# A change to a kernel

A Trainium2 kernel in raw Bass. Each change is traced through the code before it is run; then its result is given, and at the end why.

## The inputs

From the reference program:

~~~python
kernel_name = 'mk_prb_d1_jaxref_r4_8a2246'
~~~

The reference program's inputs, by name, type and shape:

~~~text
L0_attn_x: float32 [8, 1024, 256]
L0_attn_Wq: float32 [256, 256]
L0_attn_bq: float32 [256]
L0_attn_Wk: float32 [256, 256]
L0_attn_bk: float32 [256]
L0_attn_Wv: float32 [256, 256]
L0_attn_bv: float32 [256]
L0_attn_Wo: float32 [256, 256]
L0_attn_bo: float32 [256]
L0_attn_head_gates: float32 [16]
L0_attn_rel_bias: float32 [255, 16]
L0_ffn_k0: bool [512, 1024]
L0_ffn_k1: bool [1024, 1024]
L0_ffn_k2: bool [1024, 256]
L0_ffn_s0: float32 []
L0_ffn_s1: float32 []
L0_ffn_s2: float32 []
~~~

## The kernel

This version passes the check below. Parts that the changes do not touch are left out, as marked.

~~~python
from contextlib import ExitStack
import concourse.bass as bass
from concourse import mybir
F32 = mybir.dt.float32
BF16 = mybir.dt.bfloat16
U8 = mybir.dt.uint8
ALU = mybir.AluOpType
ACT = mybir.ActivationFunctionType
P = 128
H, D = 16, 16
TOPK = 32
MAXPOS = 128
# ... lines 13 to 15 left out
HQ = 4
PD = 32
# ... lines 18 to 21 left out
    def hold(eng, sem, value):
        eng.wait_ge(sem, value)
        if not isinstance(value, int):
            eng.sem_inc(tick, 1)
    return hold
def attention_ffn_kernel(nc, x, Wq, bq, Wk, bk, Wv, bv, Wo, bo, gates, rel, k0, k1, k2, s0, s1, s2, out):
    B, T, C = x.shape
    F0, F1 = k0.shape[1], k1.shape[1]
    KB = T // P
    NCH = B * 2
    CH = T // 2
    CT = CH // P
    CK = C // P
    QUADS = H // HQ
    TILES = KB * HQ
    BW = BAND * P
    FV = T // 2 + 2 * P
    assert CK == 2 and H * D == C and F0 == 1024 and F1 == 1024
    fvec = nc.dram_tensor("fvec", [H, FV], F32).ap()
# ... lines 41 to 47 stand in the diff
    nc.disable_value_cache = True
    with ExitStack() as whole:
        def tensors(ctx):
# ... lines 51 to 53 left out
        sb, _, _ = tensors(whole)
        ident = sb("ident", [P, P])
        flip = sb("flip", [P, P], BF16)
        woT = sb("woT", [P, QUADS, C])
        w0 = sb("w0", [P, CK, F0], BF16)
        w1 = sb("w1", [P, F0 // P, F1], BF16)
        w2 = sb("w2", [P, F1 // P, C], BF16)
        scales = sb("scales", [P, 3])
        with ExitStack() as early:
            sbe, _, _ = tensors(early)
            wT = sbe("wT", [P, 3, CK, C])
# ... lines 65 to 73 left out
def setup(nc, makers, g):
    sb, psum, sem = makers
    x, Wq, bq, Wk, bk, Wv, bv, Wo, bo = (g[n] for n in ("x", "Wq", "bq", "Wk", "bk", "Wv", "bv", "Wo", "bo"))
    gates, rel, k0, k1, k2, s0, s1, s2 = (g[n] for n in ("gates", "rel", "k0", "k1", "k2", "s0", "s1", "s2"))
    ident, flip, woT, wT, w0, w1, w2 = (g[n] for n in ("ident", "flip", "woT", "wT", "w0", "w1", "w2"))
    bqk, bvB, boB, scales = (g[n] for n in ("bqk", "bvB", "boB", "scales"))
    fvec, toep, far_q, block_of_key = (g[n] for n in ("fvec", "toep", "far_q", "block_of_key"))
    C, T, KB, CK, QUADS, BW, FV = (g[n] for n in ("C", "T", "KB", "CK", "QUADS", "BW", "FV"))
# ... lines 82 to 101 left out
    ps_o = psum("ps_o", [P, QUADS, C])
# ... lines 103 to 117 left out
    with nc.Block() as block:
        @block.sync
        def _(sp):
# ... lines 121 to 148 left out
            sp.dma_start(block_of_key, onehot[:, :, :].rearrange("r b c -> r (b c)")).then_inc(far_out, 16)
            for s in range(3):
                sp.wait_ge(far_done, s + 1)
                sp.dma_start(far_q[s], f_wide[:, :, :, :].rearrange("r h i c -> r h (i c)")).then_inc(far_out, 16)
            sp.wait_ge(far_out, 64)
            sp.wait_ge(band_out, 16 * (H // 4))
# ... lines 155 to 225 left out
        def _(pe):
            pe.wait_ge(loaded, LOADS)
            pe.wait_ge(ident_done, 1)
            for w in range(3):
                for kk in range(CK):
                    for o in range(CK):
                        last = pe.transpose(ps_w[:, w, kk, o * P:(o + 1) * P],
                                            w_nat[:, w, o, kk * P:(kk + 1) * P], ident[:, :])
            last.then_inc(turned, 1)
            pe.wait_ge(wo_ready, CK)
            for q in range(QUADS):
                for o in range(CK):
                    last = pe.transpose(ps_o[:, q, o * P:(o + 1) * P],
                                        wo_pad[:, o, q * HQ:(q + 1) * HQ, :].rearrange("p h d -> p (h d)"),
                                        ident[:, :])
            last.then_inc(turned, 1)
        @block.scalar
        def _(act):
            act.wait_ge(turned, 1)
            for w in range(3):
                act.activation(wT[:, w, :, :], ps_w[:, w, :, :], ACT.Copy)
            act.wait_ge(turned, 2)
            for q in range(QUADS):
                act.activation(woT[:, q, :], ps_o[:, q, :], ACT.Copy)
# ... lines 250 to 256 stand in the diff
    xt = sb("xt", [P, CT, C])
    xbo = sb("xbo", [P, CT, C])
    xn = sb("xn", [P, CT, C])
    stats = sb("stats", [P, CT, 6])
    mv = sb("mv", [P, CT, 2])
    var = sb("var", [P, CT])
    std = sb("std", [P, CT])
    rstd = sb("rstd", [P, CT])
    newt = sb("newt", [P, CT])
    xnT = sb("xnT", [P, CK, CH])
# ... lines 267 to 273 stand in the diff
    x_in = sem("x_in")
    x_used = sem("x_used")
    var_ready = sem("var_ready")
# ... lines 277 to 280 left out
    xbo_ready = sem("xbo_ready")
# ... lines 282 to 291 left out
    hold = holder(sem("tick"))
    DVE_STEPS = CT + CT + 5 + 1
    def chunks(eng, body):
        body(0, True, False)
        with eng.Fori(1, NCH - 1) as c:
            body(c, False, False)
        body(NCH - 1, False, True)
    with nc.Block() as block:
        @block.sync
        def _(sp):
            def load_x(c):
# ... lines 303 to 309 stand in the diff
                    sp.wait_ge(x_used, 2 * (c + 1))
                    load_x(c + 1)
                for n in range(NP):
                    sp.wait_ge(parts_ready, c * NP + n + 1)
                    if n < CK:
                        dst = x_parts[c // 2].rearrange("p k s (h t) -> h k p s t", h=2)[c % 2, n]
                    else:
                        dst = (q_parts if n < 2 * CK else k_parts)[c // 2].rearrange(
# ... lines 318 to 324 stand in the diff
            for n in range(2):
                sp.wait_ge(parts_out[n], 16 * NCH * NP // 2)
            sp.wait_ge(v_out, 16 * NCH)
# ... lines 328 to 340 stand in the diff
                    if n < CK:
                        hold(pool, xnT_ready, CK * c + n + 1)
                        src = xnT[:, n, :]
# ... lines 344 to 349 left out
                    for s in range(3):
                        pool.tensor_copy(dst[:, s, :], src).then_inc(parts_ready if s == 2 else pool_step, 1)
                        if s < 2:
                            pool.wait_ge(pool_step, 2 * s + 1)
                            pool.tensor_tensor(left[:, s, :], src, dst[:, s, :], ALU.subtract)\
                                .then_inc(pool_step, 1)
                            src = left[:, s, :]
# ... lines 357 to 365 left out
        def _(dve):
            def norm(c):
# ... lines 368 to 377 left out
                dve.reciprocal(rstd[:, :], std[:, :]).then_inc(dve_step, 1)
                hold(dve, dve_step, base + 2 * CT + 1)
                dve.tensor_tensor(newt[:, :], rstd[:, :], rstd[:, :], ALU.mult).then_inc(dve_step, 1)
                hold(dve, dve_step, base + 2 * CT + 2)
                dve.tensor_tensor(newt[:, :], newt[:, :], var[:, :], ALU.mult).then_inc(dve_step, 1)
                hold(dve, dve_step, base + 2 * CT + 3)
                dve.tensor_scalar(newt[:, :], newt[:, :], -0.5, 1.5, ALU.mult, ALU.add).then_inc(dve_step, 1)
                hold(dve, dve_step, base + 2 * CT + 4)
                dve.tensor_tensor(rstd[:, :], rstd[:, :], newt[:, :], ALU.mult).then_inc(dve_step, 1)
                hold(dve, dve_step, base + 2 * CT + 5)
                for t in range(CT):
                    last = dve.tensor_scalar(xn[:, t, :], xt[:, t, :], mv[:, t, 0:1], rstd[:, t:t + 1],
                                             ALU.subtract, ALU.mult)
                    if t == CT - 1:
                        last.then_inc(xn_ready, 1)
                hold(dve, xn_ready, c + 1)
                dve.sem_inc(x_used, 1)
                dve.sem_inc(dve_step, 1)
            def body(c, first, last):
                if not first:
# ... lines 398 to 404 stand in the diff
                if not last:
# ... lines 406 to 412 stand in the diff
            def root(c):
                act.wait_ge(var_ready, c + 1)
                act.activation(std[:, :], var[:, :], ACT.Sqrt).then_inc(std_ready, 1)
            def body(c, first, last):
# ... lines 417 to 419 left out
                for kk in range(CK):
                    act.activation(xnT[:, kk, :], ps_x[:, kk, :], ACT.Copy).then_inc(xnT_ready, 1)
                for u in range(QK):
# ... lines 423 to 426 left out
                    act.activation(piece[:, u % 2, :], ps_wide[:, u % 2, :], ACT.Identity,
                                   bias=bqk[:, w, m:m + 1], scale=D ** -0.5 if w == 0 else 1.0)\
# ... lines 429 to 434 left out
        def _(pe):
            def body(c, first, last):
# ... lines 437 to 445 left out
                def wide(u, k, lhs, rhs):
                    if not (first and u < 2):
                        pe.wait_ge(wide_taken, c * QK + u - 1)
                    for n in range(k):
                        mm = pe.matmul(ps_wide[:, u % 2, :], lhs(n), rhs(n), start=(n == 0), stop=(n == k - 1))
                    mm.then_inc(wide_ready, 1)
                def slim(u, k, lhs, rhs):
                    if not (first and u < 2):
                        pe.wait_ge(slim_taken, c * CT + u - 1)
                    for n in range(k):
                        mm = pe.matmul(ps_slim[:, u % 2, 0:C], lhs(n), rhs(n), start=(n == 0), stop=(n == k - 1))
                    mm.then_inc(slim_ready, 1)
# ... lines 458 to 460 left out
                for t in range(CT):
                    slim(t, CK, lambda n: xnT[:, n, t * P:(t + 1) * P], lambda n: wT[:, 2, n, :])
            chunks(pe, body)
def attend(nc, makers, g):
# ... lines 465 to 472 stand in the diff
    FT = T // QUADS
# ... lines 474 to 487 stand in the diff
    rest = sb("rest", [P, 8 + 3 * CHUNKS])
    eighth = sb("eighth", [P, CHUNKS])
    unseen = sb("unseen", [P, 2])
    hides = sb("hides", [P, 2])
    hidden_sb = sb("hidden_sb", [1, 4])
    ones = sb("ones", [P, 1])
    e_sb = sb("e_sb", [P, 4, T])
    pT = sb("pT", [P, 2, HQ, KB, P])
    top = sb("top", [P, 4, TOPK])
    neg_max = sb("neg_max", [P, 4])
    den = sb("den", [P, 2, HQ])
    rden = sb("rden", [P, 2, HQ])
    rwide = sb("rwide", [P, HQ, PD])
    orT = sb("orT", [P, 2, P])
    attnT = sb("attnT", [P, 2, P])
    y = sb("y", [P, 2, C])
    acc = sb("acc", [P, 2, KB, C])
    ps_s = psum("ps_s", [P, 2, T])
# ... lines 506 to 512 stand in the diff
    h1 = sb("h1", [P, MT, 3, FT], BF16)
    hf = sb("hf", [P, 2, 2, FT])
# ... lines 515 to 518 left out
    ffn_taken = sem("ffn_taken")
    split_step = sem("split_step")
# ... lines 521 to 526 stand in the diff
    s_ready = sem("s_ready")
    s_taken = sem("s_taken")
# ... lines 529 to 532 left out
    hidden_ready = sem("hidden_ready")
    hidden_in = sem("hidden_in")
    ones_ready = sem("ones_ready")
    max_ready = sem("max_ready")
    neg_ready = sem("neg_ready")
    e_ready = sem("e_ready")
    p_ready = sem("p_ready")
    p_turned = sem("p_turned")
    pT_ready = sem("pT_ready")
    rden_ready = sem("rden_ready")
    rwide_ready = sem("rwide_ready")
    pv_ready = sem("pv_ready")
    pv_taken = sem("pv_taken")
    attn_ready = sem("attn_ready")
    y_ready = sem("y_ready")
    y_taken = sem("y_taken")
# ... lines 549 to 567 stand in the diff
        with eng.Fori(1, NQ) as q:
            for i in range(TILES):
                body(q, i, False)
        if lag:
            for i in range(lag):
                body(NQ, i, False)
    with nc.Block() as block:
        @block.sync
        def _(sp):
            def load_qk(b, hq, slot):
                h = HQ * hq
                for r, (a, c) in enumerate(PAIRS):
                    for dst, src, s in ((q_sb, q_parts, a), (k_sb, k_parts, c)):
                        sp.dma_start(dst[D * r:D * (r + 1), slot, :, :],
                                     src[b, s, h * D:(h + HQ) * D, :].rearrange("(j d) t -> d j t", d=D))\
                          .then_inc(qk_in, 16)
                sp.dma_start(q_sb[QROWS:K_ROWS, slot, :, :],
                             far_q[:, :, h:h + HQ, :].rearrange("s r j t -> (s r) j t")).then_inc(qk_in, 16)
            def load_band(hq):
                sp.dma_start(band[:, :, :, :].rearrange("p j s c -> p j (s c)"),
                             toep[HQ * hq:HQ * (hq + 1)].rearrange("h p c -> p h c")).then_inc(band_in, 16)
# ... lines 589 to 596 stand in the diff
            def store_acc(n, b, slot):
                hold(sp, acc_y, KB * (n + 1))
                hold(sp, acc_f, n + 1)
                sp.dma_start(out[b].rearrange("(t p) e -> p t e", p=P), acc[:, slot, :, :]).then_inc(out_sent, 16)
                hold(sp, out_sent, 16 * (n + 1))
            load_band(0)
            for s in range(3):
                sp.dma_start(k_sb[QROWS + KB * s:QROWS + KB * (s + 1), :, :, :].rearrange("r a j t -> r (a j) t"),
                             block_of_key.unsqueeze(1).broadcast_to([KB, 2 * HQ, T])).then_inc(once_in, 16)
            load_qk(0, 0, 0)
            load_xp(0, 0)
            load_v(0, 0)
            load_acc(0, 0)
            def quad(hq, b, new_heads, last_of_heads):
                n = hq * B + b
                first, last = hq == 0 and new_heads, hq == QUADS - 1 and last_of_heads
                nb, nh, slot = (0, hq + 1, B % 2) if last_of_heads else (b + 1, hq, (b + 1) % 2)
                if not first:
                    hold(sp, s_ready, n * TILES)
                    if new_heads:
                        load_band(hq)
                if not last:
                    hold(sp, qk_in, QK_IN * (n + 1))
# ... lines 620 to 628 stand in the diff
                    load_acc(nb, slot)
            for hq in range(QUADS):
                quad(hq, 0, True, False)
                with sp.Fori(1, B - 1) as b:
                    quad(hq, b, False, False)
                quad(hq, B - 1, False, True)
            store_acc(NQ - 1, B - 1, (NQ - 1) % 2)
        @block.tensor
        def _(pe):
            def scores(q, i):
                qi, j, slot = i // HQ, i % HQ, q % 2
                t = q * TILES + i
                ps = ps_s[:, i % 2, :]
                near = range(max(qi - 3, 0), min(qi + 2, KB))
                for half in range(2):
                    blocks = [k for k in near if k // 4 == half]
                    mm = pe.matmul(ps[:, half * 512:(half + 1) * 512],
# ... lines 646 to 648 left out
                    for s in range(3 if blocks else 0):
                        c = (blocks[0] - qi + 3) * P
                        w = len(blocks) * P
# ... lines 652 to 681 stand in the diff
                for half in range(2):
                    if not (isinstance(t, int) and t == 0):
                        pe.wait_ge(pT_ready, 2 * t - 1 + half)
                    for k in range(4 * half, 4 * half + 4):
                        tr = pe.transpose(ps_t[:, half, (k % 4) * P:(k % 4 + 1) * P],
                                          e_sb[:, i % 4, k * P:(k + 1) * P], ident[:, :])
                    tr.then_inc(p_turned, 1)
            def body(q, i, first):
                t = q * TILES + i
                over = isinstance(q, int) and q == NQ
                if not over:
                    if i == 0:
                        if first:
# ... lines 695 to 705 stand in the diff
                if not (first and i < 3) and not (over and i >= 3):
# ... lines 707 to 752 stand in the diff
                    if unit == HU:
                        act.wait_ge(h_ready, q * HU + HU)
                    elif unit >= 2:
                        act.wait_ge(h_ready, q * HU + unit - 1)
                    elif not first:
                        act.wait_ge(*((h_ready, q * HU - 1), (acc_f, q))[unit])
                    layer = 2 if unit == HU else unit // (MT // 2)
                    ins = act.activation(hf[:, hf_slot(unit), :, :], ps_f[:, :, :],
                                         ACT.Identity if layer == 2 else ACT.Relu,
                                         scale=scales[:, layer:layer + 1])
                    if unit < HU:
                        u = unit % (MT // 2)
# ... lines 765 to 781 stand in the diff
                        act.wait_ge(pv_ready, q * KB + (i - 12) // HQ + 1)
                    for half in range(2):
# ... lines 784 to 807 stand in the diff
            def body(q, i, first):
                t = q * TILES + i
                over = isinstance(q, int) and q == NQ
                if not over:
                    hold(pool, max_ready, t + 1)
                    if not (first and i < 4):
# ... lines 814 to 844 stand in the diff
                    hold(pool, ffn_taken, q * UNITS + unit + 1)
                    src = hf[:, hf_slot(unit), :, :]
                    if unit < HU:
                        u = unit % (MT // 2)
                        parts = [(h0, h1)[unit // (MT // 2)][:, 2 * u:2 * u + 2, s, :] for s in range(3)]
                        pool.tensor_tensor(parts[1], src, parts[0], ALU.subtract)
                        pool.tensor_tensor(src, src, parts[0], ALU.subtract).then_inc(split_step, 1)
                        pool.wait_ge(split_step, 1)
# ... lines 853 to 862 stand in the diff
            def part_of(s, c):
                n = (T // 4 - c + CHUNKS - 1) // CHUNKS
# ... lines 865 to 867 left out
            def exact(i):
                s, tp, w = s_sb[:, i % 4, :], top[:, i % 4, :], work[:, :]
# ... lines 870 to 877 left out
            def body(q, i, first):
                t = q * TILES + i
# ... lines 880 to 886 stand in the diff
                        if c is not None:
                            ins = dve.max(ranks(i, 1, 8)[:, :, c], part_of(s_sb[:, i % 4, :], c))
                            if c == 3 and picks:
# ... lines 890 to 897 stand in the diff
                    deep = cand[:, (i - 1) % 4, 0:8]
                    dve.wait_ge(cand_ready, 1)
# ... lines 900 to 904 left out
                    if over:
# ... lines 906 to 920 left out
                if masks:
                    hold(dve, hidden_in, t - 1)
                    hidden = dve.value_load(hidden_sb[0:1, (i - 2) % 4:(i - 2) % 4 + 1].bitcast(mybir.dt.int32))
                    with dve.If(hidden != 0):
                        exact(i - 2)
                    hold(dve, e_ready, t - 1)
                    e, s = e_sb[:, (i - 2) % 4, :], s_sb[:, (i - 2) % 4, :]
                    mp, j = ((i - 2) // HQ) % 2, (i - 2) % HQ
                    dve.scalar_tensor_tensor(out=e, in0=s, scalar=top[:, (i - 2) % 4, TOPK - 1:TOPK], in1=e,
                                             op0=ALU.is_ge, op1=ALU.mult, accum_out=den[:, mp, j:j + 1])\
                       .then_inc(p_ready, 1)
                if picks:
                    dve.wait_ge(top_step, CHAIN + 2)
# ... lines 934 to 946 stand in the diff
def kernel(**inputs):
    import numpy as _np
# ... lines 949 to 953 left out
    for name in _INS:
# ... lines 955 to 957 left out
        args.append(nc.dram_tensor(f"in_{name}_dram", a.shape, _mybir.dt.from_np(a.dtype), kind="ExternalInput").ap())
    out = nc.dram_tensor("out_0_dram", inputs["L0_attn_x"].shape, F32, kind="ExternalOutput").ap()
# ... lines 960 to 962 left out
~~~

## The check

Each version is built for the chip and then run in the instruction-level simulator with its race detector on. The run must end, and the outputs must be finite and agree with the reference within bounds. A version can fail by a data race, a semaphore race, a deadlock, NaN or inf, wrong values, a read of memory that it has not written, or a refusal by the build. The simulator fills memory that was never written with NaN and refuses most reads of bytes that still belong to an earlier tile. The race detector takes semaphore waits and drains, with what follows from them, as order. Queue order serves between TensorE's matmuls and transposes, except in the row-tile case below; on another engine it does not order a compute instruction's write after an earlier compute instruction's read, whatever the distance. It also counts as data races, when nothing orders them, two engines on one PSUM bank and 32-partition quadrant, reads included; two matmuls from different row tiles of one tiling mode into one bank and quadrant; and two Pool instructions in which different Q7 cores both read or both write the same 16 partitions, the cores being counted from each operand's start partition. A wait on an engine's compute instruction covers its earlier compute instructions. Most reads of SBUF or PSUM bytes last written under another tensor's name are refused, padding included.

## Change 1, to the kernel above

~~~diff
--- before.py
+++ after.py
@@ -41,7 +41,7 @@
     toep = nc.dram_tensor("toep", [H, P, 3 * BW], BF16).ap()
     q_parts = nc.dram_tensor("q_parts", [B, 3, C, T], BF16).ap()
     k_parts = nc.dram_tensor("k_parts", [B, 3, C, T], BF16).ap()
-    v_pad = nc.dram_tensor("v_pad", [B, P, H, KB, PD], F32).ap()
+    v_all = nc.dram_tensor("v_all", [B, P, H, KB, D], F32).ap()
     far_q = nc.dram_tensor("far_q", [3, KB, H, T], BF16).ap()
     block_of_key = nc.dram_tensor("block_of_key", [KB, T], BF16).ap()
     x_parts = nc.dram_tensor("x_parts", [B, P, CK, 3, T], BF16).ap()
@@ -250,7 +250,7 @@
 def project(nc, makers, g):
     sb, psum, sem = makers
     x, out, ident, wT, bqk, bvB, boB = (g[n] for n in ("x", "out", "ident", "wT", "bqk", "bvB", "boB"))
-    x_parts, q_parts, k_parts, v_pad = (g[n] for n in ("x_parts", "q_parts", "k_parts", "v_pad"))
+    x_parts, q_parts, k_parts, v_all = (g[n] for n in ("x_parts", "q_parts", "k_parts", "v_all"))
     C, CK, CT, CH, NCH = (g[n] for n in ("C", "CK", "CT", "CH", "NCH"))
     QK = 2 * CK
     NP = CK + QK
@@ -267,7 +267,7 @@
     piece = sb("piece", [P, 2, CH])
     part = sb("part", [P, 2, 3, CH], BF16)
     left = sb("left", [P, 2, CH])
-    vt = sb("vt", [P, H, CT, PD])
+    vt = sb("vt", [P, H, CT, D])
     ps_x = psum("ps_x", [P, CK, CH])
     ps_wide = psum("ps_wide", [P, 2, CH])
     ps_slim = psum("ps_slim", [P, 2, 512])
@@ -303,7 +303,7 @@
                 sp.dma_start(xt[:, :, :], x[c // 2].rearrange("(h t p) e -> h p t e", p=P, h=2)[c % 2])\
                   .then_inc(x_in, 16)
             def body(c, first, last):
-                sp.wait_ge(xbo_ready, c + 2)
+                sp.wait_ge(xbo_ready, c + 1)
                 sp.dma_start(out[c // 2].rearrange("(h t p) e -> h p t e", p=P, h=2)[c % 2], xbo[:, :, :])\
                   .then_inc(res_out, 16)
                 if not last:
@@ -318,7 +318,7 @@
                             "s (m p) (h t) -> h m p s t", p=P, h=2)[c % 2, n % CK]
                     sp.dma_start(dst, part[:, n % 2, :, :]).then_inc(parts_out[n % 2], 16)
                 sp.wait_ge(slim_taken, (c + 1) * CT)
-                sp.dma_start(v_pad[c // 2].rearrange("p h (f k) d -> f p h (k d)", f=2)[c % 2],
+                sp.dma_start(v_all[c // 2].rearrange("p h (f k) d -> f p h (k d)", f=2)[c % 2],
                              vt[:, :, :, :].rearrange("p h k d -> p h (k d)")).then_inc(v_out, 16)
             load_x(0)
             chunks(sp, body)
@@ -328,13 +328,12 @@
             sp.wait_ge(res_out, 16 * NCH)
         @block.gpsimd
         def _(pool):
-            pool.memset(vt[:, :, :, :], 0.0).then_inc(xbo_ready, 1)
             def add_bias(c):
                 hold(pool, x_in, 16 * (c + 1))
                 pool.tensor_tensor(xbo[:, :, :], xt[:, :, :],
                                    boB[:, :].unsqueeze(1).broadcast_to([P, CT, C]), ALU.add)\
                     .then_inc(xbo_ready, 1)
-                hold(pool, xbo_ready, c + 2)
+                hold(pool, xbo_ready, c + 1)
                 pool.sem_inc(x_used, 1)
             def body(c, first, last):
                 for n in range(NP):
@@ -398,7 +397,7 @@
                     hold(dve, v_out, 16 * c)
                 for t in range(CT):
                     hold(dve, slim_ready, c * CT + t + 1)
-                    dve.tensor_tensor(vt[:, :, t, 0:D],
+                    dve.tensor_tensor(vt[:, :, t, :],
                                       ps_slim[:, t % 2, 0:C].rearrange("p (h d) -> p h d", d=D),
                                       bvB[:, :].rearrange("p (h d) -> p h d", d=D), ALU.add)\
                        .then_inc(slim_taken, 1)
@@ -406,7 +405,6 @@
                     hold(dve, x_turned, c + 1)
                     norm(c + 1)
             norm(0)
-            hold(dve, xbo_ready, 1)
             chunks(dve, body)
         @block.scalar
         def _(act):
@@ -465,8 +463,8 @@
     sb, psum, sem = makers
     ident, flip, woT, out = (g[n] for n in ("ident", "flip", "woT", "out"))
     w0, w1, w2, scales = (g[n] for n in ("w0", "w1", "w2", "scales"))
-    toep, x_parts, q_parts, k_parts, v_pad, far_q, block_of_key = (
-        g[n] for n in ("toep", "x_parts", "q_parts", "k_parts", "v_pad", "far_q", "block_of_key"))
+    toep, x_parts, q_parts, k_parts, v_all, far_q, block_of_key = (
+        g[n] for n in ("toep", "x_parts", "q_parts", "k_parts", "v_all", "far_q", "block_of_key"))
     B, T, C, KB, QUADS, TILES, BW = (g[n] for n in ("B", "T", "C", "KB", "QUADS", "TILES", "BW"))
     NQ = B * QUADS
     NT = NQ * TILES
@@ -474,14 +472,20 @@
     MT = w1.shape[1]
     UNITS = MT // 2 * 2 + 1
     HU = UNITS - 1
-    MMS = 12
+    PARTS = 3 * 2
+    plan = [(u, 0, PARTS * C // P) for u in range(MT // 2)]
+    for n, u in enumerate(range(MT // 2, UNITS)):
+        left = (TILES - len(plan)) // (UNITS - u) if n >= 3 else -(-(TILES - len(plan)) // (UNITS - u))
+        cuts = [PARTS * MT * c // left for c in range(left + 1)]
+        plan += [(u, a, b) for a, b in zip(cuts, cuts[1:])]
+    assert len(plan) == TILES and plan[-1][0] == HU
     K_ROWS = QROWS + 3 * KB
-    PV_LAG, OUT_LAG = 9, 11
-    PE_PV, PE_OUT = 10, 12
+    RDEN, RWIDE, PV, PV_COPY, OUT, OUT_COPY, OUT_ADD = 6, 9, 9, 11, 14, 13, 14
     q_sb = sb("q_sb", [P, 2, HQ, T], BF16)
     k_sb = sb("k_sb", [P, 2, HQ, T], BF16)
     band = sb("band", [P, HQ, 3, BW], BF16)
-    v_sb = sb("v_sb", [P, HQ, KB, PD])
+    v_next = sb("v_next", [P, HQ, KB, D])
+    v_sb = sb("v_sb", [P, HQ, KB, D])
     s_sb = sb("s_sb", [P, 4, T])
     work = sb("work", [P, T])
     cand = sb("cand", [P, 4, 8 * (CHUNKS + 1)])
@@ -506,7 +510,6 @@
     ps_t = psum("ps_t", [P, 2, 512])
     ps_o = psum("ps_o2", [P, 512])
     ps_f = psum("ps_f", [P, 2, FT])
-    flag = ps_o[0:1, 0:1]
     yc = 2 * P
     xp = sb("xp", [P, C // P, 3, FT], BF16)
     h0 = sb("h0", [P, MT, 3, FT], BF16)
@@ -521,6 +524,8 @@
     h_ready = sem("h_ready")
     acc_f = sem("acc_f")
     v_in = sem("v_in")
+    v_ready = sem("v_ready")
+    o_cleared = sem("o_cleared")
     once_in = sem("once_in")
     acc_in = sem("acc_in")
     out_sent = sem("out_sent")
@@ -549,19 +554,14 @@
     acc_y = sem("acc_y")
     hold = holder(sem("tick2"))
     QK_IN = 16 * (2 * len(PAIRS) + 1)
-    def ffn_slot(i):
-        if i % HQ == PE_PV % HQ:
-            return None
-        f = i // HQ * (HQ - 1) + (i % HQ if i % HQ < PE_PV % HQ else i % HQ - 1)
-        if f < MT // 2:
-            return f, 0, True
-        f -= MT // 2
-        return MT // 2 + f // 4, f % 4, f % 4 == 3
+    def in_group(q, i, lag):
+        return q * KB + (i - lag) // HQ if (i - lag) % HQ == 0 else None
     def ended_unit(i):
-        work = ffn_slot(i)
-        return work[0] if work and work[2] else None
+        return plan[i][0] if i + 1 == TILES or plan[i + 1][0] != plan[i][0] else None
     def hf_slot(unit):
         return 1 if unit == HU else unit % 2
+    def flag(i):
+        return ps_s[0:1, i % 2, 0:1]
     def quads(eng, body, lag):
         for i in range(TILES):
             body(0, i, True)
@@ -589,8 +589,8 @@
             def load_xp(b, hq):
                 sp.dma_start(xp[:, :, :, :], x_parts[b, :, :, :, FT * hq:FT * (hq + 1)]).then_inc(xp_in, 16)
             def load_v(b, hq):
-                sp.dma_start(v_sb[:, :, :, :].rearrange("p j k d -> p (j k d)"),
-                             v_pad[b, :, HQ * hq:HQ * (hq + 1)].rearrange("p j k d -> p (j k d)"))\
+                sp.dma_start(v_next[:, :, :, :].rearrange("p j k d -> p (j k d)"),
+                             v_all[b, :, HQ * hq:HQ * (hq + 1)].rearrange("p j k d -> p (j k d)"))\
                   .then_inc(v_in, 16)
             def load_acc(b, slot):
                 sp.dma_start(acc[:, slot, :, :], out[b].rearrange("(t p) e -> p t e", p=P)).then_inc(acc_in, 16)
@@ -620,9 +620,10 @@
                     load_qk(nb, nh, slot)
                     hold(sp, ffn_ready, n * UNITS + MT // 2)
                     load_xp(nb, nh)
+                if not last:
+                    hold(sp, v_ready, n + 1)
+                    load_v(nb, nh)
                 if not first:
-                    hold(sp, pv_ready, n * KB)
-                    load_v(b, hq)
                     store_acc(n - 1, B - 1 if new_heads else b - 1, (b + 1) % 2)
                 if not last:
                     hold(sp, acc_in, 16 * (n + 1))
@@ -652,30 +653,25 @@
                         mm = pe.matmul(ps[:, blocks[0] * P:blocks[0] * P + w], flip[:, :],
                                        band[:, j, s, c:c + w], start=False, stop=(s == 2))
                 mm.then_inc(s_ready, 1)
-            def feed_forward(q, first, unit, quarter, last):
-                if quarter == 0 and not (first and unit == 0):
+            def feed_forward(q, first, unit, a, b, last):
+                if a == 0 and not (first and unit == 0):
                     pe.wait_ge(ffn_taken, q * UNITS + unit)
                 if unit == 0:
                     pe.wait_ge(xp_in, 16 * (q + 1))
-                ks = range(C // P) if unit < MT // 2 else (2 * quarter, 2 * quarter + 1)
-                if unit == MT // 2:
-                    pe.wait_ge(h_ready, q * HU + quarter + 1)
-                if unit == HU:
-                    pe.wait_ge(h_ready, q * HU + MT // 2 + quarter + 1)
-                for k in ks:
-                    for s in range(3):
-                        for u in range(2):
-                            if unit < MT // 2:
-                                m = 2 * unit + u
-                                lhs, rhs = w0[:, k, m * P:(m + 1) * P], xp[:, k, s, :]
-                            elif unit < HU:
-                                m = 2 * (unit - MT // 2) + u
-                                lhs, rhs = w1[:, k, m * P:(m + 1) * P], h0[:, k, s, :]
-                            else:
-                                lhs, rhs = h1[:, k, s, u * P:(u + 1) * P], w2[:, k, :]
-                            mm = pe.matmul(ps_f[:, u, :], lhs, rhs,
-                                           start=(quarter == 0 and k == 0 and s == 0 and u == 0),
-                                           stop=(last and k == ks[-1] and s == 2), skip_group_check=True)
+                for n in range(a, b):
+                    k, s, u = n // PARTS, n % PARTS // 2, n % 2
+                    if n % (2 * PARTS) == 0 and unit in (MT // 2, HU):
+                        pe.wait_ge(h_ready, q * HU + (0 if unit < HU else MT // 2) + n // (2 * PARTS) + 1)
+                    if unit < MT // 2:
+                        m = 2 * unit + u
+                        lhs, rhs = w0[:, k, m * P:(m + 1) * P], xp[:, k, s, :]
+                    elif unit < HU:
+                        m = 2 * (unit - MT // 2) + u
+                        lhs, rhs = w1[:, k, m * P:(m + 1) * P], h0[:, k, s, :]
+                    else:
+                        lhs, rhs = h1[:, k, s, u * P:(u + 1) * P], w2[:, k, :]
+                    mm = pe.matmul(ps_f[:, u, :], lhs, rhs, start=(n == 0), stop=(last and n >= b - 2),
+                                   skip_group_check=True)
                 if last:
                     mm.then_inc(ffn_ready, 1)
             def turn(t, i):
@@ -695,11 +691,11 @@
                             pe.wait_ge(once_in, 48)
                         pe.wait_ge(qk_in, QK_IN * (q + 1))
                         pe.wait_ge(band_in, 16 * (q // B + 1))
-                    if not (first and i < 2):
-                        pe.wait_ge(s_taken, t - 1)
+                    if not (first and i < 4):
+                        pe.wait_ge(hidden_in, t - 3)
+                    elif i >= 2:
+                        pe.wait_ge(s_taken, i - 1)
                     scores(q, i)
-                    if ffn_slot(i):
-                        feed_forward(q, first, *ffn_slot(i))
                 if not (first and i < 5) and not (over and i >= 5):
                     pe.wait_ge(p_ready, t - 4)
                     turn(t - 5, i - 5)
@@ -707,46 +703,63 @@
                     if first and i == 3:
                         pe.wait_ge(ones_ready, 1)
                     pe.wait_ge(hides_ready, t - 2)
-                    if not (first and i < 4):
-                        pe.wait_ge(hidden_in, t - 3)
-                    if (i - 1) % HQ == PE_OUT % HQ and not (first and i <= PE_OUT):
-                        pe.wait_ge(y_taken, q * KB + (i - 1 - PE_OUT) // HQ + 1)
-                    if (i - 1) % HQ == PE_PV % HQ and not (first and i <= PE_PV):
-                        pe.wait_ge(pv_taken, q * KB + (i - 1 - PE_PV) // HQ + 1)
-                    pe.matmul(flag, hides[:, (i - 3) % 2:(i - 3) % 2 + 1], ones[:, :],
+                    if not over or i == 0:
+                        pe.wait_ge(s_taken, t)
+                    elif i == 2:
+                        pe.wait_ge(hidden_in, t - 4)
+                    pe.matmul(flag(i - 3), hides[:, (i - 3) % 2:(i - 3) % 2 + 1], ones[:, :],
                               start=True, stop=True).then_inc(hidden_ready, 1)
-                if i % HQ == PE_PV % HQ and not (first and i < PE_PV) and not (over and i >= PE_PV):
-                    m = q * KB + (i - PE_PV) // HQ
-                    mp = ((i - PE_PV) // HQ) % 2
-                    if i == PE_PV:
-                        pe.wait_ge(v_in, 16 * (q + 1))
-                    pe.wait_ge(pT_ready, 2 * HQ * (m + 1))
-                    if not (over and i >= 3):
-                        pe.wait_ge(hidden_in, t - 2)
-                    else:
+                if not (first and i < PV) and not (over and i >= PV):
+                    step = (i - PV) % HQ
+                    m = in_group(q, i, PV + step)
+                    mp = (i - PV) // HQ % 2
+                    if step == 0:
+                        if first and i == PV:
+                            pe.wait_ge(o_cleared, 1)
+                        else:
+                            pe.wait_ge(pv_taken, m)
+                        if i == PV:
+                            pe.wait_ge(v_ready, q + 1)
+                        pe.wait_ge(pT_ready, 2 * HQ * (m + 1))
+                    if step == (OUT - PV) % HQ + 1 and not (first and i < PV + HQ):
                         pe.wait_ge(y_taken, m)
-                    for k in range(KB):
+                    for k in range(KB // HQ * step, KB // HQ * (step + 1)):
                         for j in range(HQ):
-                            mm = pe.matmul(ps_o[PD * j:PD * (j + 1), 0:P], v_sb[:, j, k, :], pT[:, mp, j, k, :],
-                                           start=(k == 0), stop=(k == KB - 1))
-                    pe.wait_ge(rwide_ready, m + 1)
-                    mm = pe.transpose(ps_o[:, P:2 * P], rwide[:, :, :].rearrange("p j d -> p (j d)"), ident[:, :])
-                    mm.then_inc(pv_ready, 1)
-                if i % HQ == PE_OUT % HQ and not (first and i < PE_OUT) and not (over and i >= PE_OUT):
-                    m = q * KB + (i - PE_OUT) // HQ
-                    mp = ((i - PE_OUT) // HQ) % 2
-                    hq = q // B if i >= PE_OUT else (q - 1) // B
+                            mm = pe.matmul(ps_o[PD * j:PD * j + D, 0:P], v_sb[:, j, k, :], pT[:, mp, j, k, :],
+                                           start=(k == 0), stop=(k == KB - 1), skip_group_check=True)
+                    if step == HQ - 1:
+                        pe.wait_ge(rwide_ready, m + 1)
+                        mm = pe.transpose(ps_o[:, P:2 * P], rwide[:, :, :].rearrange("p j d -> p (j d)"),
+                                          ident[:, :])
+                        mm.then_inc(pv_ready, 1)
+                m = in_group(q, i, OUT)
+                if m is not None and not (first and i < OUT):
+                    hq = q // B if i >= OUT else (q - 1) // B
                     pe.wait_ge(attn_ready, m + 1)
-                    if not (over and i >= 3):
-                        pe.wait_ge(hidden_in, t - 2)
-                    pe.matmul(ps_o[:, yc:yc + C], attnT[:, mp, :], woT[:, hq, :], start=True, stop=True)\
-                      .then_inc(y_ready, 1)
-            quads(pe, body, PE_OUT)
+                    alone = over and i + HQ >= OUT
+                    if alone:
+                        pe.wait_ge(y_taken, m)
+                    pe.matmul(ps_o[:, yc:yc + C], attnT[:, (i - OUT) // HQ % 2, :], woT[:, hq, :],
+                              start=alone, stop=True, skip_group_check=True).then_inc(y_ready, 1)
+                if not over:
+                    feed_forward(q, first, *plan[i], ended_unit(i) is not None)
+            quads(pe, body, OUT - HQ + 1)
         @block.scalar
         def _(act):
             def body(q, i, first):
                 t = q * TILES + i
                 over = isinstance(q, int) and q == NQ
+                if not over:
+                    act.wait_ge(s_ready, t + 1)
+                    if not (first and i < 4):
+                        act.wait_ge(p_ready, t - 3)
+                    act.activation(s_sb[:, i % 4, :], ps_s[:, i % 2, :], ACT.Copy).then_inc(s_taken, 1)
+                if not (first and i < 2) and not (over and i >= 2):
+                    act.wait_ge(neg_ready, t - 1)
+                    if not (first and i < 6):
+                        act.wait_ge(p_turned, 2 * (t - 5))
+                    act.activation(e_sb[:, (i - 2) % 4, :], s_sb[:, (i - 2) % 4, :], ACT.Exp,
+                                   bias=neg_max[:, (i - 2) % 4:(i - 2) % 4 + 1]).then_inc(e_ready, 1)
                 unit = ended_unit(i)
                 if unit is not None and not over:
                     act.wait_ge(ffn_ready, q * UNITS + unit + 1)
@@ -765,17 +778,11 @@
                         ins = act.activation((h0, h1)[layer][:, 2 * u:2 * u + 2, 0, :], ps_f[:, :, :], ACT.Relu,
                                              scale=scales[:, layer:layer + 1])
                     ins.then_inc(ffn_taken, 1)
-                if not over:
-                    act.wait_ge(s_ready, t + 1)
-                    if not (first and i < 4):
-                        act.wait_ge(p_ready, t - 3)
-                    act.activation(s_sb[:, i % 4, :], ps_s[:, i % 2, :], ACT.Copy).then_inc(s_taken, 1)
-                if not (first and i < 2) and not (over and i >= 2):
-                    act.wait_ge(neg_ready, t - 1)
-                    if not (first and i < 6):
-                        act.wait_ge(p_turned, 2 * (t - 5))
-                    act.activation(e_sb[:, (i - 2) % 4, :], s_sb[:, (i - 2) % 4, :], ACT.Exp,
-                                   bias=neg_max[:, (i - 2) % 4:(i - 2) % 4 + 1]).then_inc(e_ready, 1)
+                if i == PV - 1 and not over:
+                    act.wait_ge(v_in, 16 * (q + 1))
+                    if not first:
+                        act.wait_ge(pv_ready, q * KB)
+                    act.activation(v_sb[:, :, :, :], v_next[:, :, :, :], ACT.Copy).then_inc(v_ready, 1)
                 if not (first and i < 4) and not (over and i >= 4):
                     mp, j = ((i - 4) // HQ) % 2, i % HQ
                     if not (first and i < 12):
@@ -784,24 +791,24 @@
                         act.wait_ge(p_turned, 2 * (t - 4) + 1 + half)
                         act.activation(pT[:, mp, j, 4 * half:4 * half + 4, :], ps_t[:, half, :], ACT.Copy)\
                            .then_inc(pT_ready, 1)
-                if i % HQ == (PV_LAG + 1) % HQ and not (first and i < PV_LAG + 1) and not (over and i > PV_LAG):
-                    m = q * KB + (i - PV_LAG - 1) // HQ
+                if not (first and i < 2) and not (over and i >= 2):
+                    act.wait_ge(hidden_ready, t - 1)
+                    act.activation(hidden_sb[:, (i - 2) % 4:(i - 2) % 4 + 1], flag(i - 2), ACT.Copy)\
+                       .then_inc(hidden_in, 1)
+                m = in_group(q, i, PV_COPY)
+                if m is not None and not (first and i < PV_COPY):
                     act.wait_ge(pv_ready, m + 1)
-                    if not (first and i == PV_LAG + 1):
+                    if not (first and i == PV_COPY):
                         act.wait_ge(attn_ready, m)
                     act.activation(orT[:, :, :], ps_o[:, 0:2 * P], ACT.Copy).then_inc(pv_taken, 1)
-                if not (first and i < 2) and not (over and i >= 2):
-                    act.wait_ge(hidden_ready, t - 1)
-                    act.activation(hidden_sb[:, (i - 2) % 4:(i - 2) % 4 + 1], flag, ACT.Copy)\
-                       .then_inc(hidden_in, 1)
-                if i % HQ == OUT_LAG % HQ and not (first and i < OUT_LAG) and not (over and i >= OUT_LAG):
-                    m = q * KB + (i - OUT_LAG) // HQ
+                m = in_group(q, i, OUT_COPY)
+                if m is not None and not (first and i < OUT_COPY):
                     act.wait_ge(y_ready, m + 1)
-                    if not (first and i < OUT_LAG + 2 * HQ):
+                    if not (first and i < OUT_COPY + 2 * HQ):
                         act.wait_ge(acc_y, m - 1)
-                    act.activation(y[:, ((i - OUT_LAG) // HQ) % 2, :], ps_o[:, yc:yc + C], ACT.Copy)\
+                    act.activation(y[:, (i - OUT_COPY) // HQ % 2, :], ps_o[:, yc:yc + C], ACT.Copy)\
                        .then_inc(y_taken, 1)
-            quads(act, body, OUT_LAG)
+            quads(act, body, OUT_COPY - HQ + 1)
         @block.gpsimd
         def _(pool):
             pool.memset(ones[:, :], 1.0).then_inc(ones_ready, 1)
@@ -814,31 +821,30 @@
                         hold(pool, e_ready, t - 3)
                     pool.tensor_scalar(neg_max[:, i % 4:i % 4 + 1], top[:, i % 4, 0:1], -1.0, None, ALU.mult)\
                         .then_inc(neg_ready, 1)
-                if i % HQ == 0 and not (first and i < HQ):
-                    m = q * KB + i // HQ - 1
-                    if not (over and i > 0):
-                        hold(pool, rden_ready, m + 1)
-                        if not (first and i < 2 * HQ):
-                            hold(pool, pv_ready, m)
-                        pool.tensor_copy(rwide[:, :, :],
-                                         rden[:, (i // HQ - 1) % 2, :].unsqueeze(2).broadcast_to([P, HQ, PD]))\
-                            .then_inc(rwide_ready, 1)
-                if i % HQ == (PV_LAG + 1) % HQ and not (first and i < PV_LAG + 1) and not (over and i > PV_LAG):
-                    m = q * KB + (i - PV_LAG - 1) // HQ
-                    mp = ((i - PV_LAG - 1) // HQ) % 2
+                m = in_group(q, i, RWIDE)
+                if m is not None and not (first and i < RWIDE) and not (over and i >= RWIDE):
+                    hold(pool, rden_ready, m + 1)
+                    if not (first and i == RWIDE):
+                        hold(pool, pv_ready, m)
+                    pool.tensor_copy(rwide[:, :, :],
+                                     rden[:, (i - RWIDE) // HQ % 2, :].unsqueeze(2).broadcast_to([P, HQ, PD]))\
+                        .then_inc(rwide_ready, 1)
+                m = in_group(q, i, PV_COPY)
+                if m is not None and not (first and i < PV_COPY) and not (over and i >= PV_COPY):
                     hold(pool, pv_taken, m + 1)
-                    if not (first and i < PV_LAG + 1 + 2 * HQ):
+                    if not (first and i < PV_COPY + 2 * HQ):
                         hold(pool, y_ready, m - 1)
-                    pool.tensor_tensor(attnT[:, mp, :], orT[:, 0, :], orT[:, 1, :], ALU.mult).then_inc(attn_ready, 1)
-                if i % HQ == (OUT_LAG + 1) % HQ and not (first and i < OUT_LAG + 1) and not (over and i > OUT_LAG):
-                    m = q * KB + (i - OUT_LAG - 1) // HQ
-                    tile = (i - OUT_LAG - 1) // HQ
-                    if tile % KB == 0:
+                    pool.tensor_tensor(attnT[:, (i - PV_COPY) // HQ % 2, :], orT[:, 0, :], orT[:, 1, :], ALU.mult)\
+                        .then_inc(attn_ready, 1)
+                m = in_group(q, i, OUT_ADD)
+                if m is not None and not (first and i < OUT_ADD):
+                    tile = (i - OUT_ADD) // HQ
+                    if tile == 0:
                         hold(pool, acc_in, 16 * (q + 1))
-                    if i == 0:
+                    if i == OUT_ADD % HQ:
                         hold(pool, acc_f, q)
                     hold(pool, y_taken, m + 1)
-                    a = acc[:, (q if i > OUT_LAG else q + 1) % 2, tile % KB, :]
+                    a = acc[:, (q if tile >= 0 else q + 1) % 2, tile % KB, :]
                     pool.tensor_tensor(a, a, y[:, tile % 2, :], ALU.add).then_inc(acc_y, 1)
                 unit = ended_unit(i)
                 if unit is not None and not over:
@@ -853,10 +859,10 @@
                         pool.sem_inc(split_step, -1)
                         pool.tensor_tensor(parts[2], src, parts[1], ALU.subtract).then_inc(h_ready, 1)
                     else:
-                        hold(pool, acc_y, q * KB + (TILES - 1 - OUT_LAG - 1) // HQ + 1)
+                        hold(pool, acc_y, q * KB + (TILES - 1 - OUT_ADD) // HQ + 1)
                         a = acc[:, :, :, :].rearrange("p s (g u) e -> p s g u e", u=2)[:, q % 2, q // B, :, :]
                         pool.tensor_tensor(a, a, src, ALU.add).then_inc(acc_f, 1)
-            quads(pool, body, OUT_LAG + 1)
+            quads(pool, body, OUT_ADD - HQ + 1)
         @block.vector
         def _(dve):
             CHAIN = 2 * (TOPK // 8) - 1
@@ -880,7 +886,8 @@
                 over = isinstance(q, int) and q == NQ
                 chunks = iter([] if over else range(CHUNKS))
                 picks = not (first and i < 1) and not (over and i >= 1)
-                masks = not (first and i < 2)
+                masks = not (first and i < 2) and not (over and i >= 2)
+                m = in_group(q, i, RDEN)
                 def fill(n):
                     for _ in range(n):
                         c = next(chunks, None)
@@ -890,8 +897,15 @@
                                 ins.then_inc(max_ready, 1)
                             if c == CHUNKS - 1:
                                 ins.then_inc(cand_ready, 1)
+                if m is not None and not (first and i < RDEN):
+                    dve.wait_ge(p_ready, t - 2)
                 if not over:
                     hold(dve, s_taken, t + 1)
+                if m is not None and not (first and i < RDEN):
+                    mp = (i - RDEN) // HQ % 2
+                    if not (first and i < RDEN + 2 * HQ):
+                        hold(dve, rwide_ready, m - 1)
+                    dve.reciprocal(rden[:, mp, :], den[:, mp, :]).then_inc(rden_ready, 1)
                 if picks:
                     tp = top[:, (i - 1) % 4, :]
                     src = cand[:, (i - 1) % 4, 0:8 + 3 * CHUNKS]
@@ -934,13 +948,7 @@
                     dve.sem_inc(top_step, -(CHAIN + 2))
                     dve.tensor_tensor(hides[:, (i - 1) % 2:(i - 1) % 2 + 1], unseen[:, (i - 1) % 2:(i - 1) % 2 + 1],
                                       tp[:, TOPK - 1:TOPK], ALU.is_gt).then_inc(hides_ready, 1)
-                if masks and j == HQ - 1:
-                    m = q * KB + (i - 2) // HQ
-                    hold(dve, p_ready, t - 1)
-                    if not (first and i < 3 * HQ):
-                        hold(dve, rwide_ready, m - 1)
-                    dve.reciprocal(rden[:, mp, :], den[:, mp, :]).then_inc(rden_ready, 1)
-            quads(dve, body, 2)
+            quads(dve, body, RDEN - HQ + 1)
 _INS = ["L0_attn_x", "L0_attn_Wq", "L0_attn_bq", "L0_attn_Wk", "L0_attn_bk", "L0_attn_Wv", "L0_attn_bv",
         "L0_attn_Wo", "L0_attn_bo", "L0_attn_head_gates", "L0_attn_rel_bias", "L0_ffn_k0", "L0_ffn_k1",
         "L0_ffn_k2", "L0_ffn_s0", "L0_ffn_s1", "L0_ffn_s2"]
~~~

### Trace

1. Inventory, in diff order.
 - DRAM `v_pad` becomes `v_all`, last dimension 32 to 16, with the lookup in `project`.
 - `vt` shrinks to `[P,H,CT,D]`; its memset and that memset's `xbo_ready` increment go; the three thresholds move by one.
 - `attend` gets `plan`, new lag constants, `v_next`, a 16-wide `v_sb`, semaphores `v_ready` and `o_cleared`.
 - `flag` moves from `ps_o2` to `ps_s[0:1, i % 2, 0:1]`.
 - Sync loads `v_next` behind `v_ready`.
 - PE: `feed_forward` by ranges, new waits before `scores`, PV spread over four steps into 16 rows per quadrant, output matmul with `start=alone`.
 - ACT: reordered, copies `v_next` to `v_sb`. Pool: new lags. DVE: the reciprocal moves to lag 6.

2. `v_all`: the writer sends `vt` as `p h (k d)` with CT=4, d=16 (T=1024, CH=512), and the destination splits KB=8 as f=2, k=4. Shapes match. `vt[:, :, t, :]` over t=0..3 fills all of it before `slim_taken` reaches (c+1)*4, so no padding is sent. Closed.

3. `xbo_ready`: the only increments are now one per `add_bias`. Chunk c gives c+1, and both remaining waits ask for c+1. The DVE's `hold(dve, xbo_ready, 1)` covered only the memset of `vt`, which is gone. Closed.

4. `plan`: MT = 8 and UNITS = 9. Units 0..3 take one slot each. From 28 slots, n=0 takes ceil(28/5)=6, n=1 ceil(22/4)=6, n=2 ceil(16/3)=6, n=3 10//2=5, n=4 5. The sum is 32 = TILES, and the last unit is 8 = HU. Cuts run over 6*8=48 matmuls. Both assertions hold. Unit 4 starts at i=4, needing `h_ready` 1 for n=0; Pool delivers that after unit 0, ended at i=0. Start is only on n=0 and u=1 begins on cleared bits of the same bank, as the Trainium skill's PSUM page describes for groups sharing a bank (overwrite where the bit is clear). Closed.

5. Does the flag collide with scores in `ps_s`? At PE body i, the flag for tile i-3 goes into slot (i-3)%2, the slot of tile i-1. `pe.wait_ge(s_taken, t)` says tiles up to t-1 were copied. Next body's `scores` writes that slot after `hidden_in >= t-2`, which is tile t-3's flag copied out. First trips: i=3 writes flag 0 in slot 0 after s_taken 3; i=4 waits `hidden_in, 1`. For i=2 and i=3 the wait is s_taken 1 and 2. Ordered. In the tail at i=2, `hidden_in, t-4` plus s_taken from i=0 covers slot reuse. Closed.

6. Does the reordering of ACT stall before i=9? ACT body i copies scores i, exps i-2, then waits `ffn_ready` of the unit ended at i, at the end of PE body i. PE body i needs `p_ready` t-4 (tile i-5), `hides_ready` t-2 and `s_taken` t, all supplied by ACT body i-1 or earlier and DVE work on tiles already copied. `hidden_ready` t-1 in ACT body i needs PE body i+1, whose `s_taken, t+1` was given earlier in that ACT body. Its `scores` need `hidden_in` t-2, given one ACT body earlier. `p_turned` for tile i-4 also comes from PE body i+1, behind `p_ready` t-3. No cycle up to i=8.

7. Values: `load_v(0,0)` gives v_in 16. ACT at i = PV-1 = 8 waits `v_in, 16`, copies all of `v_next` to `v_sb` and raises `v_ready` to 1. PE at i=9 waits `v_ready, 1`. Sync waits `v_ready, n+1` before overwriting `v_next`. Ordered; every byte of `v_sb` is written under its own name.

8. PE at q=0, i=9 = PV: `step = (9-9)%4 = 0`, `first` is True, so the branch taken is `pe.wait_ge(o_cleared, 1)`. Who raises `o_cleared`? The diff holds `o_cleared = sem("o_cleared")` and this wait. The added lines of ACT increment `s_taken`, `e_ready`, `v_ready`, `hidden_in`, `pv_taken`, `y_taken`; those of Pool `rwide_ready`, `attn_ready`; that of DVE `rden_ready`; those of PE `hidden_ready`, `pv_ready`, `y_ready`. None increments `o_cleared`.

9. Could an unprinted line do it? Those lines are common to both versions, and the old version defines no `o_cleared`; it would have no name to refer to. Hunk offsets also chain: after 814→821 (31 to 30 lines) comes 853→859; 880→886, 890→897, then 8 to 15 lines gives 934→948. No hunk is missing. The Pool prologue after `pool.memset(ones...)` is unchanged and no DVE or ACT prologue memset is added.

10. Consequence: `o_cleared` stays 0 and PE stops at tile 9 for ever. `pv_ready` stays 0, so ACT at i = PV_COPY = 11 would wait on it; before that, ACT at i=9 waits `ffn_ready` for unit 4 (ended at i=9), which sits behind the PE wait. DVE then lacks `s_taken`, Pool lacks `max_ready`, and sync waits on `s_ready` or `qk_in` steps. No engine can move PE.

11. Remaining places. PV writes `ps_o[PD*j:PD*j+D, 0:P]`, rows 0..15 of each quadrant, while ACT reads all 128 rows of `ps_o[:, 0:2*P]`. Rows 16..31 have no writer, since the clearing that the semaphore's name implies is absent; this would be an unwritten read, by the copy into `orT`. It lies after the stall, so it is never reached. The reciprocal at i=6 waits `p_ready, 4`, tiles 0..3 done: ordered. Output rows start at 32j, legal for column tiles.

12. Ranking: nothing before tile 9 fails on the printed lines. The wait on `o_cleared` can be met on no schedule, and it precedes the unwritten PSUM read. The forecast is a hang in the first quad of `attend`.

Verdict before the run: it deadlocks (chance of passing: 2 in 100).

### Result

The version deadlocked.

~~~text
DeadlockException: Deadlock detected!
simulate(): machine quiescent with 5 timeline(s) still parked — deadlock:
  The program has branches, so an instruction said to be still to come may never run.
  Core 0: PE is stuck at I-3156 (EventSemaphore, just before kernel.py:728): o_cleared (Sem144) is 0 and must be >= 1. Nothing found on this core adds to it.
  Core 0: PL is stuck at I-10628 (EventSemaphore, just before kernel.py:822): max_ready (Sem157) is 9 and must be >= 10. DVE I-12396 (Max, kernel.py:895) would add 1, but comes 21 instructions after I-12362, where DVE is stuck; 54 more instructions would add to it.
  Core 0: DVE is stuck at I-12362 (TensorLoad, kernel.py:937): hidden_in (Sem155) is 7 and must be >= 8. ACT I-8175 (Activation, kernel.py:796) would add 1, but comes 5 instructions after I-8167, where ACT is stuck; 56 more instructions would add to it.
  Core 0: SP is stuck at I-1327 (EventSemaphore): s_ready (Sem148) is 10 and must be >= 32. PE I-3178 (Matmult, kernel.py:646) would add 1, but comes 21 instructions after I-3156, where PE is stuck; 53 more instructions would add to it.
  Core 0: ACT is stuck at I-8167 (EventSemaphore, just before kernel.py:773): ffn_ready (Sem137) is 4 and must be >= 5. PE I-3172 (Matmult, kernel.py:673) would add 1, but comes 16 instructions after I-3156, where PE is stuck; 13 more instructions would add to it.
~~~

## Trying a fix

Step 8 found it: PE parks on `o_cleared` (Sem144), 0 where 1 is needed, and nothing adds to it. Step 11's unwritten rows are its other half. A repair must zero columns 0:P of `ps_o` and signal that; GpSimd cannot reach PSUM, so DVE's prologue serves.

~~~diff
--- before.py
+++ after.py
@@ -949,4 +949,5 @@
                     dve.tensor_tensor(hides[:, (i - 1) % 2:(i - 1) % 2 + 1], unseen[:, (i - 1) % 2:(i - 1) % 2 + 1],
                                       tp[:, TOPK - 1:TOPK], ALU.is_gt).then_inc(hides_ready, 1)
+            dve.memset(ps_o[:, 0:P], 0.0).then_inc(o_cleared, 1)
             quads(dve, body, RDEN - HQ + 1)
 _INS = ["L0_attn_x", "L0_attn_Wq", "L0_attn_bq", "L0_attn_Wk", "L0_attn_bk", "L0_attn_Wv", "L0_attn_bv",
~~~

The memset depends on nothing else in the loop and PE waits for it before its first use of `ps_o`, so tile 9 proceeds. Rows 16 to 31 of each quadrant stay zero, since PV names only the first 16, so `orT` is finite. `start=True` on the first PV matmuls keeps stale bits harmless. The risk is a fault later in the new schedule: PE, ACT and Pool lags past tile 9 and the tail have not yet run. Retraced, they look ordered. Chance of passing: 87 in 100.

The patched version passed the check.

The run confirms that the signal from DVE ends the hang, and that no fault shows up in the schedule past tile 9; the patched version was not run on a chip. The patch cures the fault: the memset both raises `o_cleared` and writes the rows that PV skips. It gives up no part of the change; only the first PV of quad 0, at tile 9, waits for it. The try's "must zero columns 0:P" asks for more than is needed: only rows 16 to 31 of each quadrant need the memset's write there, since PV overwrites rows 0 to 15 with `start=True` at `k == 0`.

## Why change 1 failed

A wait for 1 on a semaphore that starts at 0 and that no instruction raises never ends; the code and the message settle it. Before the change, the zero-padded `v_sb` let PV write all `PD` rows of each quadrant, so no clearing and no wait for one were needed. A chip would hang too: the Trainium skill's page on debugging hangs names unsatisfiable semaphore waits as a cause.

The trace in hindsight. The verdict was right. Step 8 decided it by looking for an increment of `o_cleared` among the added lines, and step 9 excluded the left-out lines because the earlier version had no such name. The result confirms both.

Step 10 is false in one place: "DVE then lacks `s_taken`". ACT gives `s_taken` for tile 9 before its `ffn_ready` wait; what DVE lacks is `hidden_in`. The doubt about sync in step 10 is settled: SP waits on `s_ready`.

Step 1 miscounts: two `xbo_ready` thresholds move by one, from `c + 2` to `c + 1`, and the third wait, `hold(dve, xbo_ready, 1)`, is removed, as step 3 says.

Step 8 counts the increments of `pv_taken`, `y_taken` and `hidden_ready` among the added lines, but the diff shows them on unchanged lines. None of them is an increment of `o_cleared`, so the finding stands.

The second fault, in step 11, the unwritten rows 16 to 31 of each quadrant, was never reached in a run; the patched version does not have it, since its memset covers them.

To carry over. When a change introduces a semaphore with a wait, find the instruction that increments it before accepting the wait; when a change narrows a write while the read stays wide, find who writes the rest of what is read.
